# A change to a kernel

A Trainium2 kernel in raw Bass. Each change is traced through the code before it is run; then its result is given, and at the end why.

## The reference

~~~python
import numpy as np
import jax
import jax.numpy as jnp
def _softmax(x, axis=-1):
    return jax.nn.softmax(x, axis=axis)
def _gelu(x):
    return jax.nn.gelu(x, approximate=True)
def _silu(x):
    return jax.nn.silu(x)
def _sigmoid(x):
    return jax.nn.sigmoid(x)
def _layernorm(x, axis=-1, eps=1e-05):
    m = jnp.mean(x, axis=axis, keepdims=True)
    v = jnp.var(x, axis=axis, keepdims=True)
    return (x - m) / jnp.sqrt(v + eps)
def _scatter_add(tgt, idx, src, axis=0):
    return tgt.at[idx].add(src)
def _segment_sum(src, seg, n):
    return jax.ops.segment_sum(src, seg, n)
kernel_name = 'mk_adj_resnorm_d2_adj_r2_8384bf'
def setup_inputs(seed: int=0):
    np.random.seed(seed)
    _w = jnp.asarray
    def _rec_inputs():
        import jax
        import jax.numpy as jnp
        _gk = jax.random.key(seed)
        x = -0.0005207 + 1.001 * jax.random.normal(jax.random.fold_in(_gk, 1), (8, 2048, 64), jnp.float32)
        _w = (1.0 + jnp.arange(2048, dtype=jnp.float32)) ** (-0.5)
        _w = _w / _w.mean()
        _pij = jnp.clip(0.00390625 * _w[:, None] * _w[None, :], 0.0, 1.0)
        _a = jax.random.uniform(jax.random.fold_in(_gk, 2), (2048, 2048)) < _pij
        adj = _a.astype(jnp.int32)
        return (x, adj)
    x, adj = _rec_inputs()
    def _L0_gnn_setup():
        import jax, jax.numpy as jnp
        import numpy as np
        B, N, FIN, FOUT = (8, 2048, 64, 64)
        NEG_SLOPE = 0.01
        key = jax.random.key(seed)
        k1, k2, k3, k4, k5 = jax.random.split(key, 5)
        inp = jax.random.normal(k1, (B, N, FIN), dtype=jnp.float32)
        adj = jax.random.randint(k2, (N, N), 0, 2, dtype=jnp.int32)
        W_w = jax.random.normal(k3, (FOUT, FIN), dtype=jnp.float32) * (1.0 / np.sqrt(FIN))
        W_b = jax.random.normal(k4, (FOUT,), dtype=jnp.float32) * 0.01
        a = jax.random.normal(k5, (2 * FOUT, N), dtype=jnp.float32) * (1.414 / np.sqrt(2 * FOUT + N))
        return {'inp': inp, 'adj': adj, 'W_w': W_w, 'W_b': W_b, 'a': a}
    _L0_gnn_all = _L0_gnn_setup()
    _L0_gnn_in = {k: v for k, v in _L0_gnn_all.items() if k in ('W_w', 'W_b', 'a')}
    del _L0_gnn_all
    def _L1_gnn_setup():
        import jax, jax.numpy as jnp
        import numpy as np
        NEG = -1e+16
        LN_EPS = 1e-05
        def _gat_layer(h, mask, b):
            scores = jnp.einsum('...nd,...md->...nm', h, h)
            scores = jnp.where(mask, scores, NEG)
            attn = jax.nn.softmax(scores, axis=-1)
            return jnp.einsum('...nm,...md->...nd', attn, h) + b
        key = jax.random.key(seed)
        ks = jax.random.split(key, 6)
        B, N, C, H, D = (8, 1024, 64, 4, 64)
        x = jax.random.normal(ks[0], (B, N, C), dtype=jnp.float32)
        graph = jax.random.randint(ks[1], (N, N), 0, 2, dtype=jnp.int32)
        bnd_h = float(np.sqrt(6.0 / (C + D)))
        Wh = jax.random.uniform(ks[2], (H, D, C), jnp.float32, -bnd_h, bnd_h)
        bh = jnp.zeros((H, D), jnp.float32)
        bnd_o = float(np.sqrt(6.0 / (H * D + D)))
        Wo = jax.random.uniform(ks[3], (D, H * D), jnp.float32, -bnd_o, bnd_o)
        bo = jnp.zeros((D,), jnp.float32)
        gamma = jnp.ones((D,), jnp.float32)
        beta = jnp.zeros((D,), jnp.float32)
        return {'x': x, 'graph': graph, 'Wh': Wh, 'bh': bh, 'Wo': Wo, 'bo': bo, 'gamma': gamma, 'beta': beta}
    _L1_gnn_all = _L1_gnn_setup()
    _L1_gnn_in = {k: v for k, v in _L1_gnn_all.items() if k in ('Wh', 'bh', 'Wo', 'bo', 'gamma', 'beta')}
    del _L1_gnn_all
    return {'x': x, 'adj': adj, 'L0_gnn_W_w': _L0_gnn_in['W_w'], 'L0_gnn_W_b': _L0_gnn_in['W_b'], 'L0_gnn_a': _L0_gnn_in['a'], 'L1_gnn_Wh': _L1_gnn_in['Wh'], 'L1_gnn_bh': _L1_gnn_in['bh'], 'L1_gnn_Wo': _L1_gnn_in['Wo'], 'L1_gnn_bo': _L1_gnn_in['bo'], 'L1_gnn_gamma': _L1_gnn_in['gamma'], 'L1_gnn_beta': _L1_gnn_in['beta']}
def reference(x, adj, L0_gnn_W_w, L0_gnn_W_b, L0_gnn_a, L1_gnn_Wh, L1_gnn_bh, L1_gnn_Wo, L1_gnn_bo, L1_gnn_gamma, L1_gnn_beta):
    import jax
    import jax.numpy as jnp
    def _L0_gnn_ref(inp, adj, W_w, W_b, a):
        import jax, jax.numpy as jnp
        import numpy as np
        B, N, FIN, FOUT = (8, 2048, 64, 64)
        NEG_SLOPE = 0.01
        h = jnp.einsum('bnf,of->bno', inp, W_w) + W_b
        h = h.at[:, 0, :].set(0.0)
        mask = (adj[1:, :] > 0).astype(h.dtype)
        neigh = jnp.einsum('ji,bjf->bif', mask, h[:, :N - 1, :])
        s = jnp.einsum('bif,fi->bi', h, a[:FOUT]) + jnp.einsum('bif,fi->bi', neigh, a[FOUT:])
        s = s.at[:, 0].set(0.0)
        hsum = h.sum(axis=1)
        h_prime = s[:, :, None] * hsum[:, None, :]
        return jnp.where(h_prime >= 0, h_prime, NEG_SLOPE * h_prime)
    def _L1_gnn_ref(x, graph, Wh, bh, Wo, bo, gamma, beta):
        import jax, jax.numpy as jnp
        import numpy as np
        NEG = -1e+16
        LN_EPS = 1e-05
        def _gat_layer(h, mask, b):
            scores = jnp.einsum('...nd,...md->...nm', h, h)
            scores = jnp.where(mask, scores, NEG)
            attn = jax.nn.softmax(scores, axis=-1)
            return jnp.einsum('...nm,...md->...nd', attn, h) + b
        B, N, C = x.shape
        H, D, _ = Wh.shape
        mask = graph + jnp.eye(N, dtype=graph.dtype) > 0
        h = jnp.einsum('bnc,hdc->bhnd', x, Wh)
        out_h = _gat_layer(h, mask[None, None], bh[None, :, None, :])
        cat = jnp.transpose(out_h, (0, 2, 1, 3)).reshape(B, N, H * D)
        z = jax.nn.leaky_relu(cat, negative_slope=0.2)
        h2 = jnp.einsum('bnk,dk->bnd', z, Wo)
        out2 = _gat_layer(h2, mask[None], bo)
        z2 = jax.nn.leaky_relu(out2, negative_slope=0.2)
        mu = jnp.mean(z2, axis=-1, keepdims=True)
        var = jnp.mean(jnp.square(z2 - mu), axis=-1, keepdims=True)
        out = (z2 - mu) * jax.lax.rsqrt(var + LN_EPS) * gamma + beta
        return out
    x = _layernorm(x + _L0_gnn_ref(x, adj, L0_gnn_W_w, L0_gnn_W_b, L0_gnn_a), axis=-1)
    x = _layernorm(x + _L1_gnn_ref(x, adj, L1_gnn_Wh, L1_gnn_bh, L1_gnn_Wo, L1_gnn_bo, L1_gnn_gamma, L1_gnn_beta), axis=-1)
    return x
_drawn_inputs = setup_inputs
def setup_inputs(seed=0):
    import zlib
    import numpy as np
    out = dict(_drawn_inputs(seed))
    spreads = {'L1_gnn_bh': (0.0, 0.1),
     'L1_gnn_bo': (0.0, 0.1),
     'L1_gnn_gamma': (1.0, 0.2),
     'L1_gnn_beta': (0.0, 0.1)}
    factors = {}
    for name, (base, spread) in spreads.items():
        noise = np.random.default_rng([zlib.crc32(name.encode()), seed]).standard_normal(out[name].shape)
        drawn = base * np.exp(spread * noise) if base else spread * noise
        out[name] = jnp.asarray(drawn.astype(out[name].dtype))
    for name, factor in factors.items():
        out[name] = (out[name] * factor).astype(out[name].dtype)
    return out
~~~

## The kernel

This version passes the check below. Parts that the changes do not touch are left out, as marked.

~~~python
from contextlib import ExitStack, contextmanager
import concourse.bass as bass
from concourse import mybir
ALU = mybir.AluOpType
ACT = mybir.ActivationFunctionType
AX = mybir.AxisListType
F32 = mybir.dt.float32
F16 = mybir.dt.float16
BF16 = mybir.dt.bfloat16
I32 = mybir.dt.int32
U32 = mybir.dt.uint32
P = 128
B, N, D = 8, 2048, 64
H = 4
NT = N // P
BD = B * D
BANK = 512
SCALE = 32768.0
MASKED_SCORE = 1e16
EPS = 1e-5
LAYER1 = B * H
INSTANCES = LAYER1 + B
# ... lines 23 to 29 stand in the diff
def build(nc, x, adj, w0, b0, a, wh, bh, wo, bo, gamma, beta, out):
    ctx = ExitStack()
    with ctx:
        def sb(name, shape, dt):
            return ctx.enter_context(nc.sbuf_tensor(name, shape, dt))
        def dram(name, shape, dt):
            return nc.dram_tensor(name, shape, dt, kind="Internal").ap()
        made = {}
        def sem(name):
            if name not in made:
                made[name] = ctx.enter_context(nc.semaphore(name))
# ... lines 41 to 47 stand in the diff
        ident = sb("ident", [P, P], F32)
        ident16 = sb("ident16", [P, P], BF16)
        off_diagonal = sb("off_diagonal", [P, P], BF16)
        ident_h = sb("ident_h", [P, P], F16)
        node_on = sb("node_on", [P, NT], F32)
        w0T2 = sb("w0T2", [P, P], F32)
        w16 = sb("w16", [P, 2, 2, H * D], F16)
        bh_rows = sb("bh_rows", [P, H, D], F32)
# ... lines 56 to 67 left out
        probsT_hi, probsT_lo = probsT[:, 0], probsT[:, 1]
        low = sb("low", [P, 2, N], F16)
        outs = sb("outs", [P, 2, NT * D], F32)
        scratch = sb("scratch", [P, NT * D], F32)
# ... lines 72 to 74 left out
        row_inv = sb("row_inv", [P, 2, NT], F32)
# ... lines 76 to 93 left out
        ps = ctx.enter_context(nc.psum_tensor("ps", [P, 8, BANK], F32))
# ... lines 95 to 97 left out
        def unrolled(eng, step, first, count):
            second = first == LAYER1
            def run(i, p, fresh=False):
                for t in range(NT):
                    def back(lag, t=t):
# ... lines 103 to 112 left out
            last = first + count - 1
# ... lines 114 to 120 left out
        def col(ap, i, w=1):
            return ap[:, i * w:(i + 1) * w] if isinstance(i, int) else ap[:, bass.ts(i, w)]
        def gate(eng, name):
            eng.sem_inc(sem(f"{name}_gate"), 1)
        def since(eng, s, n):
            if not (isinstance(n, int) and n <= 0):
                eng.wait_ge(s, n)
        def stage16(buffer, u, at, n):
            return buffer[:, u, at // 2:(at + n) // 2].bitcast(F16)
        def x_parts(u):
# ... lines 131 to 152 stand in the diff
            with nc.Fori(1, B - 1, engines=(eng.engine,), hint_back_edge=True) as b:
                for w in range(4):
                    step(b * 4 + w, w, b)
            for w in range(4):
                step((B - 1) * 4 + w, w, B - 1)
        def h_parts(u):
            return stage16(probs, u, 0, H * G * P)
        def hT_parts(u):
            return stage16(probs, u, H * G * P, H * G * P)
        def banks16(bank, n):
            return ps[:, bank:bank + n, :].rearrange("p a n -> p (a n)").bitcast(F16)
# ... lines 164 to 171 left out
        def within(k):
            return not isinstance(k, int) or 0 <= k < UNITS
# ... lines 174 to 180 left out
        def out_slot(tt):
            return ps[:, 6 + tt // 4 % 2, tt % 4 * D:(tt % 4 + 1) * D]
# ... lines 183 to 186 left out
        def stores(k, u):
            return (k - u) * 8
        def by_tile(ap):
            return ap.rearrange("p (t c) -> p t c", c=D)
        def over_features(ap):
            return ap.rearrange("p (t o) -> p t o", o=1).to_broadcast([P, NT, D])
        def parameter(k):
            return rows[:, k:k + 1, :].to_broadcast([P, NT, D])
        def x1_of(b):
            return col(xs, b, NT * D)
        def y_of(b):
            return (hi_lo[:, 0].bitcast(F32), lo_hi[:, 0].bitcast(F32), v_parts[:, 0].bitcast(F32),
                    hi_lo[:, 1].bitcast(F32), lo_hi[:, 1].bitcast(F32), v_parts[:, 1].bitcast(F32), outs[:, 0], outs[:, 1])[b]
        def ln_of(k, b):
# ... lines 201 to 210 stand in the diff
        def group_out(held, k):
            return outs[:, held, k * 4 * D:(k + 1) * 4 * D]
        def group_squares(k):
            return operands[:, 2, 0, k % 2 * 8 * D:(k % 2 + 1) * 8 * D].bitcast(F32)
# ... lines 215 to 219 left out
        def _(sp):
# ... lines 221 to 224 left out
            sp.dma_start(bh_rows[:, :, :].rearrange("p h d -> p (h d)"),
                         bh.rearrange("h d -> (h d)").rearrange("(o n) -> o n", o=1).to_broadcast([P, H * D])).then_inc(sem("weights_loaded"), 16)
# ... lines 227 to 247 left out
            def serve_units(b):
                for j in range(NT // G):
# ... lines 250 to 257 left out
                    sp.dma_start((hT_d[b * H * P:(b + 1) * H * P, j * G * P:(j + 1) * G * P] if isinstance(b, int) else
                                  hT_d[bass.ts(b, H * P), j * G * P:(j + 1) * G * P]).rearrange("(h q) n -> q h n", h=H),
                                 hT_parts(u).rearrange("p (h n) -> p h n", h=H)).then_inc(sem(f"hT_stored{u}"), 16)
            with sp.Fori(0, B - 1) as b:
                serve_units(b)
            def load_part(i, parity, k):
                s = sem(f"operands{parity}")
                if k == 3:
                    sp.dma_start(v_parts[:, parity, :], h_d[:, i, :] if isinstance(i, int) else h_d[:, bass.ds(i, 1), :]).then_inc(s, 16)
# ... lines 267 to 269 left out
                sp.dma_start(to[row:row + rows_, parity, :],
                             hT_d[at:at + rows_, :] if isinstance(i, int) else hT_d[bass.ds(at, rows_), :]).then_inc(s, 16)
            for u in range(2):
                sp.wait_ge(sem(f"h_stored{u}"), 8 * (UNITS - NT // G))
                sp.wait_ge(sem(f"hT_stored{u}"), 8 * (UNITS - NT // G))
# ... lines 275 to 278 left out
                load_part(1, 1, k)
            for u in range(2):
                sp.wait_ge(sem(f"h_stored{u}"), 8 * UNITS)
                sp.wait_ge(sem(f"hT_stored{u}"), 8 * UNITS)
# ... lines 283 to 289 stand in the diff
                    if back(2):
                        sp.wait_ge(sem(f"low{half}"), g - 1)
                        gate(sp, "sp")
                        if half == 0:
                            since(sp, sem("weighed"), g - 3)
                            gate(sp, "sp")
                        w = slice(half * N // 2, (half + 1) * N // 2)
                        sp.dma_start_transpose(lowT[:, u, w].rearrange("p (c q) -> p c q", q=P), low[:, u, w]).then_inc(sem(f"low_turned{half}{u}"), 16)
                k = t - 3
                if 0 <= k < OPERAND_DMAS and not (isinstance(i, int) and i in (0, LAYER1 - 1, LAYER1, INSTANCES - 1)):
                    if k == 0:
                        sp.wait_ge(sem("high_weighed"), i * NT)
                        gate(sp, "sp")
                        sp.wait_ge(sem("weighed"), i * NT)
                        gate(sp, "sp")
                    load_part(i + 1, 1 - p, k)
                if t == 10 and not (isinstance(i, int) and i in (0, LAYER1, INSTANCES - 1)):
                    store_z(i - 1, 1 - p, LAYER1 if second else 0)
                if t == 14 and second and isinstance(i, int) and i == INSTANCES - 1:
                    sp.wait_ge(sem("weighed"), i * NT)
                    sp.wait_ge(sem("high_weighed"), i * NT)
                    for b in range(3):
# ... lines 312 to 337 stand in the diff
                    store_h2T(b if w == 3 else b - 1, (w + 1) % 4)
                if within(k - 2):
                    store_h2(b if w >= 2 else b - 1, (w + 2) % 4)
# ... lines 341 to 360 stand in the diff
            store_h2T(B - 1, 1)
            store_h2(B - 1, 2)
# ... lines 363 to 371 stand in the diff
            for b in range(3, 6):
                load_y(b)
            for b in range(B):
                once(sp, "done", b + 1)
                sp.dma_start(out[b].rearrange("(p t) c -> p (t c)", t=NT), x1_of(b)).then_inc(sem("out_stored"), 16)
            sp.wait_ge(sem("out_stored"), 16 * B)
        @block.gpsimd
        def _(pool):
# ... lines 380 to 385 left out
            pool.affine_select(out=ident[:, :], in_=ident[:, :], compare_op=ALU.not_equal, fill=1.0,
                               base=0, pattern=[[-1, P]], channel_multiplier=1).then_inc(sem("pool_const"), 1)
# ... lines 388 to 390 left out
            pool.tensor_copy(ident_h[:, :], ident[:, :]).then_inc(sem("pool_const"), 1)
            pool.tensor_scalar(off_diagonal[:, :], ident[:, :], -1.0, 1.0, ALU.mult, ALU.add).then_inc(sem("off_made"), 1)
# ... lines 393 to 412 left out
            pool.tensor_copy(bias.rearrange("p (b h) d -> p b (h d)", h=H),
                             bh_rows[:, :, :].rearrange("p (o h) d -> p o (h d)", o=1).to_broadcast([P, B, H * D])).then_inc(sem("bias_made"), 1)
            def mask_step(t):
                m = col(mask, t, N)
                pool.tensor_scalar(m, m, -1.0, MASKED_SCORE, ALU.add, ALU.mult).then_inc(sem("mask_scaled"), 1)
# ... lines 418 to 420 left out
                pool.tensor_tensor(d, d, off_diagonal[:, :], ALU.mult).then_inc(sem("mask_ready"), 1)
# ... lines 422 to 425 left out
            def tile_step(g, i, t, p, back, second):
                u = 1 - t % 2
                if back(1):
                    pool.wait_ge(sem("exp_done"), g)
                    gate(pool, "pool")
                    for half in range(2):
                        if back(3):
                            pool.wait_ge(sem(f"low_turned{half}{u}"), turns(g - 3, u))
                            gate(pool, "pool")
# ... lines 435 to 447 stand in the diff
            pe.wait_ge(sem("pool_const"), 7)
            pe.wait_ge(sem("weights_loaded"), 16 * 9)
            pe.transpose(ps[0:D, 0, 0:D], w_nat[0:D, 0:D], ident[0:D, 0:D])
            for k in range(2):
                pe.transpose(ps[0:D, 0, D + k * P:D + (k + 1) * P], w_nat[:, D + k * D:D + (k + 1) * D], ident[:, :])
            for k in range(H):
                last = pe.transpose(ps[0:D, 1, k * D:(k + 1) * D], w_nat[0:D, 3 * D + k * D:3 * D + (k + 1) * D], ident[0:D, 0:D])
            last.then_inc(sem("weights_turned"), 1)
            for q in range(4):
                for j in range(4):
                    last = pe.transpose(ps[:, 2 + q, j * P:(j + 1) * P],
                                        a_in.rearrange("f (p t) -> f t p", t=NT)[:, 4 * q + j, :], ident[:, :])
                last.then_inc(sem("a_turned"), 1)
            pe.wait_ge(sem("weights_copied"), 2)
            pe.wait_ge(sem("a_copied"), 4)
            def make_h(t, u):
                pe.wait_ge(sem("x_staged"), t + 1)
                for k in range(4):
                    last = pe.transpose(ps[:, 4 + u, k * P:(k + 1) * P], work[:, u, k * P:(k + 1) * P], ident[:, :])
                last.then_inc(sem("xT"), 1)
                pe.wait_ge(sem("xT_copied"), t + 1)
                since(pe, sem("h32"), t)
                for k in range(4):
                    last = pe.matmul(ps[:, 6 + u, k * P:(k + 1) * P], work2[:, u, k * P:(k + 1) * P], w0T2[:, :], start=True, stop=True)
                last.then_inc(sem("h_ready"), 1)
            def products(sweep, u, t, hi, lo, start, stop):
                for j in range(4):
# ... lines 475 to 477 left out
                    last = pe.matmul(ps[:, 4 * u + j, :], m, lo, start=False, stop=stop)
# ... lines 479 to 495 left out
            for t in range(NT):
                pe.matmul(ps[:, 4, :], ones16, h_hi[:, t * BD:(t + 1) * BD], start=(t == 0), stop=False)
                last = pe.matmul(ps[:, 4, :], ones16, h_lo[:, t * BD:(t + 1) * BD], start=False, stop=(t == NT - 1))
# ... lines 499 to 509 left out
            def turn_x1(k, u):
                since(pe, sem("x1_lo"), k + 1)
                since(pe, sem("p1_xT_copied"), k - 1)
                for s in range(G):
                    last = pe.transpose(banks16(u, 1)[:, s * P:(s + 1) * P],
                                        x_parts(u).rearrange("p s k c -> p s (k c)")[:, s, :], ident_h[:, :])
                last.then_inc(sem("p1_xT"), 1)
            def turn_h(k, u):
# ... lines 518 to 520 left out
                for c in range(H * G):
                    last = pe.transpose(banks16(6, 2)[:, c * P:(c + 1) * P], h_parts(u)[:, c * P:(c + 1) * P], ident_h[:, :])
                last.then_inc(sem("p1_hT"), 1)
            def p1_step(k, u):
                pe.wait_ge(sem("p1_xT_copied"), k + 1)
                since(pe, sem("p1_lo"), k - 1)
                for s in range(G):
                    o = ps[:, 2 + 2 * u + s // 2, (s % 2) * H * D:(s % 2 + 1) * H * D]
                    for part in range(2):
                        last = pe.matmul(o, xT_parts(u)[:, s * P:(s + 1) * P], w16[:, 0, part, :], start=(part == 0), stop=(part == 1))
# ... lines 531 to 539 left out
            def tile_step(g, i, t, p, back, second):
# ... lines 541 to 545 left out
                if back(4):
                    old, held, tt = back(4)
                    for c in range(NT):
                        if c % 8 == 0:
                            pe.wait_ge(sem(f"low_turned{c // 8}{u}"), turns(g - 4, u))
                        added = pe.matmul(out_slot(tt), lowT[:, u, c * P:(c + 1) * P], v_parts[:, held, c * P:c * P + D],
                                          start=False, stop=(c == NT - 1))
                    added.then_inc(sem("weighed"), 1)
                for half in range(2):
# ... lines 555 to 561 left out
                    if turning:
                        if half == 0:
                            pe.wait_ge(sem("exp_done"), g - 1)
                        since(pe, sem(f"high_copied{half}"), g - 2)
# ... lines 566 to 569 left out
                if back(3):
                    old, held, tt = back(3)
                    if tt % 4 == 0:
                        since(pe, sem("out_copied"), old * 4 + tt // 4 - 1)
                    for c in range(NT):
                        if c % 8 == 0:
                            pe.wait_ge(sem(f"high_copied{c // 8}"), g - 2)
                        w = highT[:, 1 - u, c * P:(c + 1) * P]
                        pe.matmul(out_slot(tt), w, v_parts[:, held, c * P:c * P + D], start=(c == 0), stop=False)
                        added = pe.matmul(out_slot(tt), w, v_parts[:, held, c * P + D:(c + 1) * P], start=False, stop=False)
                    added.then_inc(sem("high_weighed"), 1)
# ... lines 581 to 597 stand in the diff
                pe.wait_ge(sem("p2_zT_a"), k + 1)
                pe.wait_ge(sem("p2_zT_b"), k + 1)
                since(pe, sem("p2_lo"), k - 1)
                for s in range(G):
                    for h in range(H):
                        for part in range(2):
                            last = pe.matmul(ps[:, 4 + u, s * D:(s + 1) * D], zT_parts(u)[:, (h * G + s) * P:(h * G + s + 1) * P],
                                             w16[:, 1, part, h * D:(h + 1) * D],
                                             start=(h == 0 and part == 0), stop=(h == H - 1 and part == 1))
                last.then_inc(sem("p2_h"), 1)
# ... lines 608 to 617 stand in the diff
            act.wait_ge(sem("a_turned"), 4)
            for q in range(4):
                act.copy(aT[:, 4 * q:4 * q + 4, :], ps[:, 2 + q, :].rearrange("p (j n) -> p j n", j=4)).then_inc(sem("a_copied"), 1)
            with strided(act, 0, NT, 2) as t:
                for u in range(2):
                    act.wait_ge(sem("xT"), t + u + 1)
                    act.wait_ge(sem("h_ready"), t + u)
                    act.copy(work2[:, u, :], ps[:, 4 + u, :]).then_inc(sem("xT_copied"), 1)
                    act.wait_ge(sem("h32"), t + u + 1)
                    act.activation(h_hi[:, bass.ts(t + u, BD)], h32[:, u * BD:(u + 1) * BD], ACT.Copy,
                                   scale=node_on[:, bass.ds(t + u, 1)]).then_inc(sem("hi_made"), 1)
            act.wait_ge(sem("hsum_ready"), 1)
            act.copy(hsum[:, :], ps[:, 4, :]).then_inc(sem("hsum_copied"), 1)
            def normalize(i):
                sm = small[:, :, i % 2 * B:(i % 2 + 1) * B]
                act.wait_ge(sem("a_rstd"), i + 1)
                for b in range(B):
                    scaled = act.activation(x_btc[:, b, i, :], pair(centred(i))[:, b, :], ACT.Copy, scale=sm[:, 3, b:b + 1])
                scaled.then_inc(sem("x1_done"), 1)
# ... lines 637 to 649 left out
            def copy_hT(k, u):
                act.wait_ge(sem("p1_hT"), k + 1)
                since(act, sem(f"hT_stored{u}"), stores(k, u))
                act.copy(hT_parts(u)[:, 0:2 * G * P], banks16(6, 1)).then_inc(sem("p1_hT_a"), 1)
            def p1_step(k, u):
                act.wait_ge(sem("p1_h"), k + 1)
                since(act, sem("p1_hT"), k - 1)
                since(act, sem(f"h_stored{u}"), stores(k, u))
                act.copy(by_tiles(h_parts(u), 0), products(u)).then_inc(sem("p1_hi"), 1)
# ... lines 659 to 664 left out
            copy_hT(UNITS - 1, 1)
            def tile_step(g, i, t, p, back, second):
                u = t % 2
                if back(1):
                    old, held, tt = back(1)
                    if isinstance(i, int) and i == 0 and t <= 2:
                        act.wait_ge(sem(f"h_stored{t - 1}"), 8 * UNITS)
                        act.wait_ge(sem(f"hT_stored{t - 1}"), 8 * UNITS)
                    act.wait_ge(sem("max_shifted"), g)
                    since(act, sem("turned1"), g - 2)
# ... lines 675 to 689 stand in the diff
            unrolled(act, tile_step, 0, LAYER1)
            def copy_zT(k, u):
# ... lines 692 to 713 stand in the diff
            def square_x(b):
                once(act, "centred2", b + 1)
                if b >= 2:
                    once(act, "ssq2", b - 1)
                act.square(squares(b), x1_of(b)).then_inc(sem("n_squared2"), 1)
            def scale_tiles(v, rstd):
                for t in range(NT):
                    scaled = act.activation(v[:, t * D:(t + 1) * D], v[:, t * D:(t + 1) * D], ACT.Copy, scale=rstd[:, t:t + 1])
                return scaled
            def scale_y(b):
                once(act, "root", b // 4 + 1)
                if b < 6:
                    act.wait_ge(sem(f"y_loaded{b}"), 16)
                scale_tiles(y_of(b), ln_of(2, b)).then_inc(sem(f"n_scaled{b}"), 1)
            def scale_x(b):
                once(act, "root2", b // 4 + 1)
                scale_tiles(x1_of(b), ln_of(5, b)).then_inc(sem("n_done"), 1)
# ... lines 731 to 743 left out
        def _(dve):
# ... lines 745 to 841 left out
            def tile_step(g, i, t, p, back, second):
                u = t % 2
                for c in range(2):
                    if t < NT:
                        dve.wait_ge(sem(f"scores{c}"), g + 1)
                        if c == 0:
                            since(dve, sem("exp_done"), g - 1)
                        else:
                            dve.wait_ge(sem("masked0"), g + 1)
                        gate(dve, "dve")
                        w = slice(c * 2 * BANK, (c + 1) * 2 * BANK)
                        start = 3.0e38 if c == 0 else neg_max0[:, u:u + 1]
                        dve.tensor_tensor_reduce(scores[:, u, w], ps[:, 2 * c:2 * c + 2, :].rearrange("p a n -> p (a n)"),
                                                 mask[:, t * N + c * 2 * BANK:t * N + (c + 1) * 2 * BANK], -1.0, start, ALU.add, ALU.min,
                                                 (neg_max0 if c == 0 else neg_max)[:, u:u + 1]).then_inc(sem(f"masked{c}"), 1)
                if t < NT:
                    dve.wait_ge(sem("masked1"), g + 1)
                    dve.tensor_scalar(shifted_max[:, u:u + 1], neg_max[:, u:u + 1], LOG_SCALE, None, ALU.add).then_inc(sem("max_shifted"), 1)
                if back(2):
# ... lines 861 to 868 stand in the diff
                        dve.wait_ge(sem("exp_done"), g - 1)
                        dve.reciprocal(row_inv[:, held, tt - 3:tt + 1], row_sum[:, held, tt - 3:tt + 1]).then_inc(sem("inverse"), 1)
                if back(4) and back(4)[2] % 4 == 3:
                    old, held, tt = back(4)
# ... lines 873 to 896 stand in the diff
                    dve.wait_ge(sem("n_sum"), n)
# ... lines 898 to 910 stand in the diff
                    dve.tensor_reduce(ln[:, 1, first:first + 4] if isinstance(old, int) else ln[:, 1, bass.ds(first, 4)],
                                      by_tile(group_squares(k)), AX.X, ALU.add).then_inc(sem("n_ssq"), 1)
            dve.wait_ge(sem("mask_ready"), NT)
            dve.wait_ge(sem("bias_made"), 1)
            unrolled(dve, tile_step, 0, LAYER1)
            def copy_zT(k, u):
# ... lines 917 to 945 stand in the diff
                once(dve, "root", 1)
                dve.tensor_tensor(by_tile(y_of(b)), by_tile(y_of(b)), over_features(ln_of(2, b)), ALU.mult).then_inc(sem(f"n_scaled{b}"), 1)
            def centre_x(b):
                x1 = x1_of(b)
                dve.wait_ge(sem(f"n_scaled{b}"), 1)
                dve.wait_ge(sem("beta_added"), B)
                dve.tensor_tensor(x1, x1, y_of(b), ALU.add).then_inc(sem("n_added"), 1)
                once(dve, "added", b + 1)
                dve.tensor_reduce(ln_of(3, b), by_tile(x1), AX.X, ALU.add).then_inc(sem("n_sum2"), 1)
                once(dve, "sum2", b + 1)
                dve.tensor_scalar(ln_of(3, b), ln_of(3, b), -1.0 / D, None, ALU.mult).then_inc(sem("n_mean2"), 1)
                once(dve, "mean2", b + 1)
                dve.tensor_tensor(by_tile(x1), by_tile(x1), over_features(ln_of(3, b)), ALU.add).then_inc(sem("n_centred2"), 1)
            def spread_x(b):
                once(dve, "squared2", b + 1)
                dve.tensor_reduce(ln_of(4, b), by_tile(squares(b)), AX.X, ALU.add).then_inc(sem("n_ssq2"), 1)
# ... lines 962 to 1018 left out
~~~

## The check

Each version is built for the chip and then run in the instruction-level simulator with its race detector on. The run must end, and the outputs must be finite and agree with the reference within bounds. A version can fail by a data race, a semaphore race, a deadlock, NaN or inf, wrong values, a read of memory that it has not written, or a refusal by the build. The simulator fills memory that was never written with NaN and refuses most reads of bytes that still belong to an earlier tile.

## Change 1, to the kernel above

~~~diff
--- before.py
+++ after.py
@@ -23,7 +23,7 @@
 OPERAND_DMAS = 4
 G = 4
 UNITS = B * NT // G
-FLUSH = 5
+FLUSH = 8
 NORM_FLUSH = 9
 LOG_SCALE = 10.397207708399179
 HALF = NT // 2 * D
@@ -41,7 +41,7 @@
             return made[name]
         hT_d = dram("hT_d", [INSTANCES * P, N], F16)
         h_d = dram("h_d", [P, INSTANCES, NT * P], F16)
-        z_d = dram("z_d", [P, LAYER1, NT * D], F32)
+        z_d = dram("z_d", [P, LAYER1, NT * P], F16)
         mask = sb("mask", [P, NT * N], BF16)
         xs = sb("xs", [P, B * NT * D], F32)
         x_btc = xs[:, :].rearrange("p (b t c) -> p b t c", b=B, t=NT)
@@ -131,22 +131,20 @@
             return stage16(scores, u, 0, G * P).rearrange("p (s k c) -> p s k c", s=G, k=2)
         def xT_parts(u):
             return stage16(scores, u, G * P, G * P)
-        def z_in(w):
-            return (outs[:, 0, :], low[:, 0, :].bitcast(F32), low[:, 1, :].bitcast(F32), outs[:, 1, :])[w]
         def z_parts(w):
             return stage16(scores, w // 2, w % 2 * H * G * P, H * G * P)
-        def z_split(w, part):
-            return z_parts(w).rearrange("p (c k d) -> p c k d", k=2, d=D)[:, :, part, :]
-        def z_columns(w):
-            return z_in(w).rearrange("p (c d) -> p c d", d=D)
+        def z_halves(held, k, part):
+            return outs[:, held, :].bitcast(F16).rearrange("p (t k d) -> p t k d", k=2, d=D)[:, 4 * k:4 * k + 4, part, :]
+        def group_tmp(k):
+            return scratch[:, k % 2 * 4 * D:(k % 2 + 1) * 4 * D]
         def zT_parts(u):
             return stage16(probs, u, 0, H * G * P)
-        def h2_parts(u):
-            return probsT_hi[:, u, 0, :]
-        def h2_part(u, part):
-            return h2_parts(u).rearrange("p (s k d) -> p s k d", s=G, k=2)[:, :, part, :]
-        def h2T_parts(u):
-            return probsT_hi[:, u, 1, :]
+        def h2_parts(w):
+            return probsT_hi[:, w % 2, w // 2 * 2, :]
+        def h2_part(w, part):
+            return h2_parts(w).rearrange("p (s k d) -> p s k d", s=G, k=2)[:, :, part, :]
+        def h2T_parts(w):
+            return probsT_hi[:, w % 2, w // 2 * 2 + 1, :]
         def quads(eng, step):
             for w in range(4):
                 step(w, w, 0)
@@ -201,10 +199,10 @@
             return ln[:, k, b * NT:(b + 1) * NT]
         def squares(b):
             return scores[:, 0, b % 2 * NT * D:(b % 2 + 1) * NT * D]
-        def group_at(back, lag):
+        def group_at(back, lag, second):
             if back(lag) and back(lag)[2] % 4 == 3:
                 old, held, tt = back(lag)
-                return old, held, tt // 4, (old - LAYER1) * 4 + tt // 4 + 1
+                return old, held, tt // 4, (old - (LAYER1 if second else 0)) * 4 + tt // 4 + 1
             return None
         def group_bank(k):
             return ps[:, 6 + k % 2, 0:4 * D]
@@ -283,7 +281,7 @@
             def store_z(i, p, base=0):
                 sp.wait_ge(sem("out_copied"), i * 4 + 4)
                 gate(sp, "sp")
-                sp.dma_start(z_d[:, i - base, :] if isinstance(i, int) else z_d[:, bass.ds(i - base, 1), :], outs[:, p, :]).then_inc(sem(f"z_stored{p}"), 16)
+                sp.dma_start(z_d[:, i - base, :] if isinstance(i, int) else z_d[:, bass.ds(i - base, 1), :], outs[:, p, :].bitcast(F16)).then_inc(sem(f"z_stored{p}"), 16)
             def tile_step(g, i, t, p, back, second):
                 u = t % 2
                 for half in range(2):
@@ -312,26 +310,26 @@
                         load_y(b)
             def load_y(b):
                 sp.wait_ge(sem(f"z_stored{b % 2}"), 8 * (LAYER1 + b - b % 2) + 16)
-                sp.dma_start(y_of(b), z_d[:, b, :]).then_inc(sem(f"y_loaded{b}"), 16)
+                sp.dma_start(y_of(b).bitcast(F16), z_d[:, b, :]).then_inc(sem(f"y_loaded{b}"), 16)
             def load_z(b, w):
-                sp.dma_start(z_in(w).rearrange("p (h n) -> p h n", h=H),
-                             z_d[:, b * H:(b + 1) * H, w * G * D:(w + 1) * G * D] if isinstance(b, int) else
-                             z_d[:, bass.ts(b, H), w * G * D:(w + 1) * G * D]).then_inc(sem(f"z_in{w}"), 16)
+                sp.dma_start(z_parts(w).rearrange("p (h n) -> p h n", h=H),
+                             z_d[:, b * H:(b + 1) * H, w * G * P:(w + 1) * G * P] if isinstance(b, int) else
+                             z_d[:, bass.ts(b, H), w * G * P:(w + 1) * G * P]).then_inc(sem(f"z_in{w}"), 16)
             def store_h2(b, w):
                 sp.wait_ge(sem("p2_lo"), b * 4 + w + 1)
                 gate(sp, "sp")
                 sp.dma_start(h_d[:, LAYER1 + b, w * G * P:(w + 1) * G * P] if isinstance(b, int) else
                              h_d[:, bass.ds(b + LAYER1, 1), w * G * P:(w + 1) * G * P],
-                             h2_parts(w % 2)).then_inc(sem(f"h2_stored{w % 2}"), 16)
+                             h2_parts(w)).then_inc(sem(f"h2_stored{w}"), 16)
             def store_h2T(b, w):
                 sp.wait_ge(sem("p2_hT"), b * 4 + w + 1)
                 gate(sp, "sp")
                 sp.dma_start(hT_d[(LAYER1 + b) * P:(LAYER1 + b + 1) * P, w * G * P:(w + 1) * G * P] if isinstance(b, int) else
                              hT_d[bass.ts(b + LAYER1, P), w * G * P:(w + 1) * G * P],
-                             h2T_parts(w % 2)).then_inc(sem(f"h2T_stored{w % 2}"), 16)
+                             h2T_parts(w)).then_inc(sem(f"h2T_stored{w}"), 16)
             def p2_step(k, w, b):
                 if within(k + 4):
-                    sp.wait_ge(sem("p2_zlo"), k + 1)
+                    sp.wait_ge(sem("p2_zT"), k + 1)
                     gate(sp, "sp")
                     load_z(b + 1, w)
                 if within(k - 3):
@@ -341,20 +339,19 @@
             unrolled(sp, tile_step, 0, LAYER1)
             for b in range(4):
                 sp.wait_ge(sem(f"z_stored{b % 2}"), 16 * (b // 2 + 1))
-            load_z(0, 0)
+            sp.wait_ge(sem("exp_done"), LAYER1 * NT)
+            for w in range(4):
+                load_z(0, w)
             store_z(LAYER1 - 1, 1)
             for u in range(2):
                 for half in range(2):
                     sp.wait_ge(sem(f"low_turned{half}{u}"), turns(LAYER1 * NT - 2 + u, u))
-            load_z(0, 1)
-            load_z(0, 2)
             for u in range(2):
                 sp.wait_ge(sem(f"z_stored{u}"), 8 * LAYER1)
-            load_z(0, 3)
             quads(sp, p2_step)
-            for u in range(2):
-                sp.wait_ge(sem(f"h2_stored{u}"), 8 * UNITS - 16)
-                sp.wait_ge(sem(f"h2T_stored{u}"), 8 * UNITS - 16 * (1 + u))
+            for w in range(4):
+                sp.wait_ge(sem(f"h2_stored{w}"), 4 * UNITS - 16)
+                sp.wait_ge(sem(f"h2T_stored{w}"), 4 * UNITS - 16)
             for i in range(2):
                 for k in range(OPERAND_DMAS):
                     load_part(LAYER1 + i, i, k)
@@ -363,9 +360,9 @@
             store_h2T(B - 1, 2)
             store_h2(B - 1, 3)
             store_h2T(B - 1, 3)
-            for u in range(2):
-                sp.wait_ge(sem(f"h2_stored{u}"), 8 * UNITS)
-                sp.wait_ge(sem(f"h2T_stored{u}"), 8 * UNITS)
+            for w in range(4):
+                sp.wait_ge(sem(f"h2_stored{w}"), 4 * UNITS)
+                sp.wait_ge(sem(f"h2T_stored{w}"), 4 * UNITS)
             unrolled(sp, tile_step, LAYER1, B)
             sp.wait_ge(sem("weighed"), INSTANCES * NT)
             sp.wait_ge(sem("high_weighed"), INSTANCES * NT)
@@ -435,13 +432,8 @@
                         w = slice(half * N // 2, (half + 1) * N // 2)
                         pool.tensor_tensor(low[:, u, w], probs[:, u, w], high[:, u, w], ALU.subtract).then_inc(sem(f"low{half}"), 1)
             unrolled(pool, tile_step, 0, LAYER1)
-            def p2_step(k, w, b):
-                pool.wait_ge(sem("p2_zhi"), k + 1)
-                gate(pool, "pool")
-                pool.tensor_tensor(z_split(w, 1), z_columns(w), z_split(w, 0), ALU.subtract).then_inc(sem("p2_zlo"), 1)
-                if w == 3:
-                    pool.tensor_tensor(by_tile(x1_of(b)), by_tile(x1_of(b)), parameter(3), ALU.add).then_inc(sem("beta_added"), 1)
-            quads(pool, p2_step)
+            with pool.Fori(0, B) as b:
+                pool.tensor_tensor(by_tile(x1_of(b)), by_tile(x1_of(b)), parameter(3), ALU.add).then_inc(sem("beta_added"), 1)
             unrolled(pool, tile_step, LAYER1, B)
         @block.tensor
         def _(pe):
@@ -581,17 +573,18 @@
             unrolled(pe, tile_step, 0, LAYER1)
             def turn_z(k, w):
                 u = w % 2
-                pe.wait_ge(sem("p2_zlo"), k + 1)
+                pe.wait_ge(sem(f"z_in{w}"), (k - w) * 4 + 16)
                 since(pe, sem("p2_zT_a"), k - 1)
                 since(pe, sem("p2_zT_b"), k - 1)
                 for c in range(H * G):
                     last = pe.transpose(banks16(2 * u, 2)[:, c * P:(c + 1) * P], z_parts(w)[:, c * P:(c + 1) * P], ident_h[:, :])
                 last.then_inc(sem("p2_zT"), 1)
-            def turn_h2(k, u):
+            def turn_h2(k, w):
+                u = w % 2
                 pe.wait_ge(sem("p2_lo"), k + 1)
                 since(pe, sem("p2_hT"), k - 1)
                 for s in range(G):
-                    last = pe.transpose(banks16(6 + u, 1)[:, s * P:(s + 1) * P], h2_parts(u)[:, s * P:(s + 1) * P], ident_h[:, :])
+                    last = pe.transpose(banks16(6 + u, 1)[:, s * P:(s + 1) * P], h2_parts(w)[:, s * P:(s + 1) * P], ident_h[:, :])
                 last.then_inc(sem("p2_turned"), 1)
             def p2_step(k, w, b):
                 u = w % 2
@@ -608,10 +601,10 @@
                 if within(k + 1):
                     turn_z(k + 1, (w + 1) % 4)
                 if within(k - 1):
-                    turn_h2(k - 1, 1 - u)
+                    turn_h2(k - 1, (w + 3) % 4)
             turn_z(0, 0)
             quads(pe, p2_step)
-            turn_h2(UNITS - 1, 1)
+            turn_h2(UNITS - 1, 3)
             unrolled(pe, tile_step, LAYER1, B)
         @block.scalar
         def _(act):
@@ -675,15 +668,28 @@
                     since(act, sem("low1"), g - 2)
                     act.activation(probs[:, 1 - u, :], scores[:, 1 - u, :], ACT.Exp, bias=shifted_max[:, 1 - u:2 - u], scale=-1.0,
                                    accum_out=row_sum[:, held, tt:tt + 1]).then_inc(sem("exp_done"), 1)
-                if second and group_at(back, 5):
-                    old, held, k, n = group_at(back, 5)
+                if group_at(back, 5, second) and not second:
+                    old, held, k, n = group_at(back, 5, second)
+                    act.wait_ge(sem("out_biased"), n)
+                    act.activation(group_bank(k), group_tmp(k), ACT.Copy, scale=0.2).then_inc(sem("out_fifth"), 1)
+                if group_at(back, 6, second) and not second:
+                    old, held, k, n = group_at(back, 6, second)
+                    act.wait_ge(sem("out_leaky"), n)
+                    if k == 0:
+                        since(act, sem(f"z_stored{held}"), (old - held) * 8)
+                    act.copy(z_halves(held, k, 0), by_tile(group_bank(k))).then_inc(sem("out_high"), 1)
+                if second and group_at(back, 5, second):
+                    old, held, k, n = group_at(back, 5, second)
                     act.wait_ge(sem("n_biased"), n)
                     act.activation(group_bank(k), group_out(held, k), ACT.Copy, scale=0.2).then_inc(sem("n_fifth"), 1)
-                if second and group_at(back, 7):
-                    old, held, k, n = group_at(back, 7)
+                if second and group_at(back, 7, second):
+                    old, held, k, n = group_at(back, 7, second)
                     act.wait_ge(sem("n_centred"), n)
                     act.square(group_squares(k), group_bank(k)).then_inc(sem("n_squared"), 1)
                 if back(2):
+                    if second and isinstance(i, int) and i == LAYER1 and t < 4:
+                        act.wait_ge(sem(f"h2_stored{2 + u}"), 4 * UNITS)
+                        act.wait_ge(sem(f"h2T_stored{2 + u}"), 4 * UNITS)
                     since(act, sem("high_weighed"), g - 3)
                     act.wait_ge(sem("turned1"), g - 1)
                     act.copy(highT[:, u, N // 2:N], high_bank(1)).then_inc(sem("high_copied1"), 1)
@@ -692,22 +698,14 @@
                 act.wait_ge(sem("p2_zT"), k + 1)
                 since(act, sem("p2_h"), k - 1)
                 act.copy(zT_parts(u)[:, 0:2 * G * P], banks16(2 * u, 1)).then_inc(sem("p2_zT_a"), 1)
-            def head_z(k, w):
-                act.wait_ge(sem("p2_leaky"), k + 1)
-                since(act, sem("p2_zT"), k - 3)
-                act.copy(z_split(w, 0), z_columns(w)).then_inc(sem("p2_zhi"), 1)
             def p2_step(k, w, b):
                 u = w % 2
-                if within(k + 3):
-                    head_z(k + 3, (w + 3) % 4)
                 act.wait_ge(sem("p2_h"), k + 1)
                 since(act, sem("p2_turned"), k - 1)
-                since(act, sem(f"h2_stored{u}"), stores(k, u))
-                act.copy(h2_part(u, 0), ps[:, 4 + u, 0:G * D].rearrange("p (s d) -> p s d", s=G)).then_inc(sem("p2_hi"), 1)
+                since(act, sem(f"h2_stored{w}"), (k - w) * 4)
+                act.copy(h2_part(w, 0), ps[:, 4 + u, 0:G * D].rearrange("p (s d) -> p s d", s=G)).then_inc(sem("p2_hi"), 1)
                 if within(k + 1):
                     copy_zT(k + 1, 1 - u)
-            for w in range(3):
-                head_z(w, w)
             copy_zT(0, 0)
             quads(act, p2_step)
             unrolled(act, tile_step, LAYER1, B)
@@ -861,8 +859,8 @@
                     dve.wait_ge(sem("turned0"), g - 1)
                     since(dve, sem("high_weighed"), g - 3)
                     if second and isinstance(i, int) and i == LAYER1 and t < 4:
-                        dve.wait_ge(sem(f"h2_stored{u}"), 8 * UNITS)
-                        dve.wait_ge(sem(f"h2T_stored{u}"), 8 * UNITS)
+                        dve.wait_ge(sem(f"h2_stored{u}"), 4 * UNITS)
+                        dve.wait_ge(sem(f"h2T_stored{u}"), 4 * UNITS)
                     dve.tensor_copy(highT[:, u, 0:N // 2], high_bank(0)).then_inc(sem("high_copied0"), 1)
                     old, held, tt = back(2)
                     if tt % 4 == 3:
@@ -873,24 +871,35 @@
                     k = tt // 4
                     dve.wait_ge(sem("weighed"), g - 3)
                     dve.wait_ge(sem("inverse"), old * 4 + k + 1)
-                    if k == 0:
+                    if k == 0 and second:
                         gate(dve, "dve")
                         since(dve, sem(f"z_stored{held}"), (old - held) * 8)
                     gate(dve, "dve")
                     for tt in range(4 * k, 4 * k + 4):
-                        added = dve.scalar_tensor_tensor(outs[:, held, tt * D:(tt + 1) * D], out_slot(tt), row_inv[:, held, tt:tt + 1],
+                        added = dve.scalar_tensor_tensor(outs[:, held, tt * D:(tt + 1) * D] if second else group_tmp(k)[:, tt % 4 * D:(tt % 4 + 1) * D], out_slot(tt), row_inv[:, held, tt:tt + 1],
                                                          rows[:, 1, :] if second else bias[:, old, :] if isinstance(old, int) else bias[:, bass.ds(old, 1), :].rearrange("p o d -> p (o d)"),
                                                          ALU.mult, ALU.add)
-                    added.then_inc(sem("n_biased" if second else "out_copied"), 1)
+                    added.then_inc(sem("n_biased" if second else "out_biased"), 1)
                 if second:
-                    normalize(back)
-            def normalize(back):
-                if group_at(back, 5):
-                    old, held, k, n = group_at(back, 5)
+                    normalize(back, second)
+                else:
+                    split_z(back, second)
+            def split_z(back, second):
+                if group_at(back, 5, second):
+                    old, held, k, n = group_at(back, 5, second)
+                    dve.wait_ge(sem("out_fifth"), n)
+                    dve.tensor_tensor(group_bank(k), group_bank(k), group_tmp(k), ALU.max).then_inc(sem("out_leaky"), 1)
+                if group_at(back, 7, second):
+                    old, held, k, n = group_at(back, 7, second)
+                    dve.wait_ge(sem("out_high"), n)
+                    dve.tensor_tensor(z_halves(held, k, 1), by_tile(group_bank(k)), z_halves(held, k, 0), ALU.subtract).then_inc(sem("out_copied"), 1)
+            def normalize(back, second):
+                if group_at(back, 5, second):
+                    old, held, k, n = group_at(back, 5, second)
                     dve.wait_ge(sem("n_fifth"), n)
                     dve.tensor_tensor(group_bank(k), group_bank(k), group_out(held, k), ALU.max).then_inc(sem("n_leaky"), 1)
-                if group_at(back, 6):
-                    old, held, k, n = group_at(back, 6)
+                if group_at(back, 6, second):
+                    old, held, k, n = group_at(back, 6, second)
                     mean = ln[:, 0, k % 2 * 4:k % 2 * 4 + 4]
                     dve.wait_ge(sem("n_leaky"), n)
                     dve.tensor_reduce(mean, by_tile(group_bank(k)), AX.X, ALU.add).then_inc(sem("n_sum"), 1)
@@ -898,13 +907,13 @@
                     dve.tensor_scalar(mean, mean, -1.0 / D, None, ALU.mult).then_inc(sem("n_mean"), 1)
                     dve.wait_ge(sem("n_mean"), n)
                     dve.tensor_tensor(by_tile(group_bank(k)), by_tile(group_bank(k)), over_four(mean), ALU.add).then_inc(sem("n_centred"), 1)
-                if group_at(back, 7):
-                    old, held, k, n = group_at(back, 7)
+                if group_at(back, 7, second):
+                    old, held, k, n = group_at(back, 7, second)
                     dve.wait_ge(sem("n_squared"), n)
                     dve.tensor_tensor(by_tile(group_out(held, k)), by_tile(group_bank(k)),
                                       rows[:, 2:3, :].to_broadcast([P, 4, D]), ALU.mult).then_inc(sem("out_copied"), 1)
-                if group_at(back, 9):
-                    old, held, k, n = group_at(back, 9)
+                if group_at(back, 9, second):
+                    old, held, k, n = group_at(back, 9, second)
                     dve.wait_ge(sem("n_squared"), n)
                     gate(dve, "dve")
                     first = (old - LAYER1) * NT + 4 * k
@@ -917,29 +926,23 @@
                 dve.wait_ge(sem("p2_zT"), k + 1)
                 since(dve, sem("p2_h"), k - 1)
                 dve.tensor_copy(zT_parts(u)[:, 2 * G * P:4 * G * P], banks16(2 * u + 1, 1)).then_inc(sem("p2_zT_b"), 1)
-            def copy_h2T(k, u):
+            def copy_h2T(k, w):
+                u = w % 2
                 dve.wait_ge(sem("p2_turned"), k + 1)
-                since(dve, sem(f"h2T_stored{u}"), stores(k, u))
-                dve.tensor_copy(h2T_parts(u), banks16(6 + u, 1)[:, 0:G * P]).then_inc(sem("p2_hT"), 1)
-            def leaky_z(k, w):
-                dve.wait_ge(sem(f"z_in{w}"), (k - w) * 4 + 16)
-                dve.scalar_tensor_tensor(z_in(w), z_in(w), 0.2, z_in(w), ALU.mult, ALU.max).then_inc(sem("p2_leaky"), 1)
+                since(dve, sem(f"h2T_stored{w}"), (k - w) * 4)
+                dve.tensor_copy(h2T_parts(w), banks16(6 + u, 1)[:, 0:G * P]).then_inc(sem("p2_hT"), 1)
             def p2_step(k, w, b):
                 u = w % 2
-                if within(k + 4):
-                    leaky_z(k + 4, w)
                 dve.wait_ge(sem("p2_hi"), k + 1)
-                dve.tensor_tensor(h2_part(u, 1), ps[:, 4 + u, 0:G * D].rearrange("p (s d) -> p s d", s=G), h2_part(u, 0),
+                dve.tensor_tensor(h2_part(w, 1), ps[:, 4 + u, 0:G * D].rearrange("p (s d) -> p s d", s=G), h2_part(w, 0),
                                   ALU.subtract).then_inc(sem("p2_lo"), 1)
                 if within(k + 1):
                     copy_zT(k + 1, 1 - u)
                 if within(k - 1):
-                    copy_h2T(k - 1, 1 - u)
-            for w in range(4):
-                leaky_z(w, w)
+                    copy_h2T(k - 1, (w + 3) % 4)
             copy_zT(0, 0)
             quads(dve, p2_step)
-            copy_h2T(UNITS - 1, 1)
+            copy_h2T(UNITS - 1, 3)
             unrolled(dve, tile_step, LAYER1, B)
             def scale_y(b):
                 dve.wait_ge(sem(f"y_loaded{b}"), 16)
~~~

### Trace

1. Hunks in order.
 - `FLUSH` 5 to 8.
 - `z_d` becomes F16 `[P, 32, NT*P]`, the same bytes.
 - `z_in`, `z_split` and `z_columns` go. `z_halves` (outs as F16) and `group_tmp` (scratch) arrive. `h2_parts` and `h2T_parts` get four slots.
 - `group_at` takes `second`.
 - SP: `store_z` and `load_y` move F16 views. `load_z` lands in `z_parts` (scores). h2 stores use four semaphores each. New `exp_done` wait.
 - Pool: the z split goes; beta becomes a plain loop.
 - PE: `turn_z` waits on `z_in{w}`; `turn_h2` uses slot w.
 - ACT: `out_fifth`, `out_high`, and new waits before highT's upper half; `head_z` goes.
 - DVE: the biased result goes to `group_tmp`, then `split_z`; `leaky_z` goes.

2. Do the lags fit the flush? Tile 15 at lag 7 is reached at t = 22. The flush loop is left out, but `NORM_FLUSH = 9` serves lag 9 (t = 24) in the second layer, so 8 reaches t = 23.

3. Can the four-stage chain deadlock? Group k fires on DVE lag 4 at step 4k+7 (`out_biased`), ACT lag 5 at 4k+8 (`out_fifth`), DVE lag 5 at 4k+8 (`out_leaky`), ACT lag 6 at 4k+9 (`out_high`), DVE lag 7 at 4k+10 (`out_copied`). Of DVE's work, ACT at step g waits only on step g-1. DVE at g waits on ACT's step g, whose exp needs `max_shifted` g from DVE's step g-1. `weighed >= g-3` comes from PE's back(4), fed by exp three steps earlier. No cycle. Counts: n = old*4+k+1, so 1 for the first group, 66 for instance 16 group 1, 128 for the last; one increment per group matches.

4. Is bank 6 or 7 reused too early? `group_bank(k)` overlays `out_slot`, and `out_copied` now fires three steps later. PE starts group k+2 at step 4k+11 behind `out_copied >= old*4 + k + 1`, meaning groups through k are finished. That increment belongs to the subtract, the bank's last reader, at 4k+10. Group k+1 uses the other bank. At an instance boundary the count is old*4-1, the same distance. The PSUM collision rule of the Trainium skill is respected.

5. Is `group_tmp` reread or overwritten wrongly? DVE writes it, ACT reads after `out_biased`, and DVE reads after `out_fifth`, which also orders DVE's own read after its write. Two groups later DVE overwrites the half; by then it has waited on `out_high` of group k, which follows both reads. Scratch has 1024 columns and 512 are used. Other uses of scratch are in left-out lines.

6. outs: ACT waits `z_stored{held}` at `(old - held) * 8` before the k = 0 high half. Instance 2 needs 16, instance 31 needs 240: all earlier stores of that parity. DVE writes low halves only after `out_high`, so the removed DVE wait is inherited. `store_z(i)` waits `i*4+4`; at t = 10 of i+1 that is past t = 6, where the last group ends.

7. Operands: ACT writes F32 to PSUM, DVE `max` takes one PSUM and one SBUF input, and the subtract likewise; F16 outputs go only to SBUF. Legal. Layout: `z_halves` stores (t, k, d), 128 halves per tile; `load_z` takes columns w*512..w*512+511 for four heads, giving chunk h*G+s as (k, d), which the transpose and `zT_parts` index expect.

8. load_z(0, w) overwrites scores. SP first waits `exp_done` at 512, so the last reader of scores is finished, and exp itself followed `masked1`. `z_stored` covers instances 0..3. Later loads wait `p2_zT >= k+1`, the end of PE's reading of that slot. For k = 4 (b = 1, w = 0) `turn_z` waits 32; for k = 31, (31-3)*4+16 = 128. They match.

9. The removed `p2_zlo` carried Pool's ordering into phase two. Can ACT write zT over `probs` while Pool still subtracts tile 510 or 511? ACT's flush waits `out_biased` 128; DVE signals it after `weighed` 512, PE after `low_turned`, SP after `low`, Pool's own increment. Closed. PE's banks 0..3 were read by DVE before `max_shifted`, hence before `exp_done` 512.

10. Beta now runs right after Pool's first unrolled phase. Does anyone still read xs? The x1 split and normalisation precede the tile loops on their engines, and Pool has waited on exp for all tiles. The final readers wait `beta_added` at B; the loop gives 8 increments.

11. h2 slots: u = w%2, index 0/1 for w < 2 and 2/3 for w >= 2. Each semaphore gets 8*16 = 128 = `4 * UNITS`. At the `-16` wait, h2T has been issued through k = 28 and h2 through k = 29, so 112 is reachable; where an eighth store is issued, the producer had already waited for 112, so partial increments cannot stand in for the seventh. DVE's half of highT covers w = u, ACT's covers w = 2+u, and each waits its own pair. probsT's third dimension is not printed; 2048 halves per u give four rows of 512.

12. In the second layer, F32 y rows pass through DRAM under an F16 view. Same-dtype copies keep the bits, and the reader views F32 again. Low mantissa halves can form an F16 NaN pattern. Could that count as NaN on the way? No value is computed in F16 there; whether the simulator inspects copied bits is not shown, so some doubt stays.

13. Weighing: no printed line gives a race, deadlock or wrong index. The riskiest new access is the in-place work in banks 6 and 7, closed by PE's `since(pe, sem("out_copied"), old * 4 + tt // 4 - 1)`. Next is zT over probs, closed by ACT's wait on `out_biased`. The residual risk is the F16 view of F32 bits. The forecast is a pass.

Verdict before the run: it passes the check (chance of passing: 73 in 100).

### Result

The version produced NaN or inf.

~~~text
NonfiniteError: outs has 4117 nan elements, 1.5705108642578125%
~~~

## Trying a fix

Step 12 left this doubt. `outs[:, p, :].bitcast(F16)` holds 262144 elements; second-layer F32 mantissa bits form its 131072 low halves. About one in 32 has an all-ones F16 exponent, near 4096: the 4117 reported. `load_y` repeats the view, so y needs an F32 path.

~~~diff
--- before.py
+++ after.py
@@ -43,4 +43,5 @@
         h_d = dram("h_d", [P, INSTANCES, NT * P], F16)
         z_d = dram("z_d", [P, LAYER1, NT * P], F16)
+        y_d = dram("y_d", [P, B, NT * D], F32)
         mask = sb("mask", [P, NT * N], BF16)
         xs = sb("xs", [P, B * NT * D], F32)
@@ -282,5 +283,7 @@
                 sp.wait_ge(sem("out_copied"), i * 4 + 4)
                 gate(sp, "sp")
-                sp.dma_start(z_d[:, i - base, :] if isinstance(i, int) else z_d[:, bass.ds(i - base, 1), :], outs[:, p, :].bitcast(F16)).then_inc(sem(f"z_stored{p}"), 16)
+                to = y_d if base else z_d
+                held_out = outs[:, p, :] if base else outs[:, p, :].bitcast(F16)
+                sp.dma_start(to[:, i - base, :] if isinstance(i, int) else to[:, bass.ds(i - base, 1), :], held_out).then_inc(sem(f"z_stored{p}"), 16)
             def tile_step(g, i, t, p, back, second):
                 u = t % 2
@@ -311,5 +314,5 @@
             def load_y(b):
                 sp.wait_ge(sem(f"z_stored{b % 2}"), 8 * (LAYER1 + b - b % 2) + 16)
-                sp.dma_start(y_of(b).bitcast(F16), z_d[:, b, :]).then_inc(sem(f"y_loaded{b}"), 16)
+                sp.dma_start(y_of(b), y_d[:, b, :]).then_inc(sem(f"y_loaded{b}"), 16)
             def load_z(b, w):
                 sp.dma_start(z_parts(w).rearrange("p (h n) -> p h n", h=H),
~~~

Second-layer rows now keep F32 on both DMA sides, while `z_d` still carries real F16 halves. `base` is 32 for every second-layer store and 0 otherwise, so indices 0 to 5 match `load_y`. All semaphore counts stay. The extra DRAM tensor takes no SBUF. The first failure may have hidden a later race or a wrong value in the second layer, which leaves some risk. Chance of passing: 86 in 100.

The patched version passed the check.

The run confirms that F32 second-layer rows pass when stored and loaded as F32, and it showed no second fault; the patched version was not run on a chip. The patch only quiets the check: the stores and loads move the same bytes as before, under the dtype in which they were written. It adds no wait and keeps the F16 path of `z_d`. It gives up sharing one DRAM tensor, adding `y_d`. The hunk in `load_y` was not tested alone.

## Why change 1 failed

The deciding rule, that a copied operand is tested under the dtype of the view through which it is read, is read from the message and from the patch that passed. Before the change `z_d` was F32 and `store_z` sent `outs[:, p, :]` uncast, which protected both layers. The Trainium skill's DMA page makes a plain copy a memcpy and ties casting to differing dtypes, and `y_of(b)` is read as F32 again, so the bytes are unchanged.

On a chip. Only the checker objects to this; by the code and the pages no harm to the result on a chip follows (not run).

The trace in hindsight. Step 12 reached the place and left it open. The forecast of a pass then took the copy as not tested, although the check lists NaN or inf among the failures and the step had already found the pattern.

Nor did it count. With about 1 in 64 of all halves non-finite, a second-layer store without one is practically impossible, so the open point was whether a DMA operand is inspected. The printed `LAYER1 if second else 0` in the call of `store_z`, the F32 `outs` written by `normalize`, and `.bitcast(F16)` sufficed for that arithmetic.

Recounted, the numbers in steps 3, 4, 6, 8 and 11 hold. Step 13 weighed wrongly: it ranked the in-place work in banks 6 and 7 and zT over probs, in which the run of the patched version showed no fault, above the F16 view, which was the fault.

To carry over. When a change recasts a buffer for a DMA, check what dtype each phase that uses the DMA really wrote there. F32 data of moderate size with evenly spread low mantissa bits, read through an F16 view, shows about one non-finite half in 64 to a finiteness check, while finite F16 pairs read through an F32 view stay finite.
